# A change to a kernel

A Trainium2 kernel in raw Bass. Each change is traced through the code before it is run; then its result is given, and at the end why.

## The inputs

From the reference program:

~~~python
kernel_name = 'mk_decoder_postln_d2_seqx_r8_e0ef51'
~~~

The reference program's inputs, by name, type and shape:

~~~text
x: float32 [32, 128, 128]
ctx_768: float32 [32, 128, 96]
mask_BxS2_bf1: bool [32, 128]
mask_BxS_bk0: bool [32, 128]
L0_attn_w_rms_mix: float32 [128]
L0_attn_Wg: float32 [128, 128]
L0_attn_bg: float32 [128]
L0_attn_Wv: float32 [128, 128]
L0_attn_bv: float32 [128]
L0_attn_Wd: float32 [128, 128]
L0_attn_bd: float32 [128]
L0_attn_w_rms_attn: float32 [128]
L0_attn_Wqkv: float32 [384, 128]
L0_attn_Wo: float32 [128, 128]
L0_attn_w_rms_ffn: float32 [128]
L0_attn_Wgate: float32 [512, 128]
L0_attn_Wup: float32 [512, 128]
L0_attn_Wout: float32 [128, 512]
L0_xattn_Wq: float32 [128, 128]
L0_xattn_Wk: float32 [96, 128]
L0_xattn_Wv: float32 [96, 128]
L0_xattn_Wo: float32 [128, 128]
L0_ffn_w1: float32 [512, 128]
L0_ffn_b1: float32 [512]
L0_ffn_w2: float32 [128, 512]
L0_ffn_b2: float32 [128]
L1_attn_wq_conv: float32 [128, 1, 4]
L1_attn_bq_conv: float32 [128]
L1_attn_wk_conv: float32 [128, 1, 4]
L1_attn_bk_conv: float32 [128]
L1_attn_wv_conv: float32 [128, 1, 4]
L1_attn_bv_conv: float32 [128]
L1_attn_Wq: float32 [1024, 128]
L1_attn_bq: float32 [1024]
L1_attn_Wk: float32 [1024, 128]
L1_attn_bk: float32 [1024]
L1_attn_Wv: float32 [1024, 128]
L1_attn_bv: float32 [1024]
L1_attn_Wad: float32 [64, 128]
L1_attn_bad: float32 [64]
L1_attn_Wau: float32 [1024, 64]
L1_attn_bau: float32 [1024]
L1_attn_Wbeta: float32 [16, 128]
L1_attn_bbeta: float32 [16]
L1_attn_rms_w: float32 [16, 64]
L1_attn_Wgd: float32 [64, 128]
L1_attn_bgd: float32 [64]
L1_attn_Wgu: float32 [16, 64]
L1_attn_bgu: float32 [16]
L1_attn_Wo: float32 [128, 1024]
L1_attn_bo: float32 [128]
L1_xattn_Wq: float32 [128, 128]
L1_xattn_Wkv: float32 [256, 96]
L1_ffn_W_fc: float32 [512, 128]
L1_ffn_W_proj: float32 [128, 512]
~~~

## The kernel

This version passes the check below. Parts that the changes do not touch are left out, as marked.

~~~python
from contextlib import ExitStack
import numpy as np
import concourse.bass as bass
from concourse import mybir
F32 = mybir.dt.float32
BF16 = mybir.dt.bfloat16
U8 = mybir.dt.uint8
ALU = mybir.AluOpType
ACT = mybir.ActivationFunctionType
AX_X = mybir.AxisListType.X
P = 128
NB = 32
# ... lines 13 to 18 left out
FT = DFF // P
DK = 64
NP = H // 2
# ... lines 22 to 30 left out
    one = np.float32(1.0)
    def spikes(y):
        mem, count = np.float32(0.0), 0
        for _ in range(steps):
# ... lines 35 to 52 left out
class Part:
    def __init__(self, sem, name, pe, act, dve, pool):
        self.PE, self.AC, self.DV, self.PO = Steps(pe), Steps(act), Steps(dve), Steps(pool)
        self.pe, self.act, self.dve, self.pool, self.loaded, self.stored = (
            [sem(f"{who}_{name}{s}") for s in range(LANES)]
# ... lines 58 to 62 left out
        self.at = {n: i + 1 for i, n in enumerate(self.names)}
        self.said = [0] * LANES
    def step(self, lane, name):
        assert self.names[self.said[lane] % len(self.names)] == name, (name, self.names[self.said[lane] % len(self.names)])
        self.said[lane] += 1
        return 1
    def upto(self, it, name):
        return it * len(self.names) + (FIRST + self.at[name])
# ... lines 71 to 80 left out
def slots_of(stages, orders, tails=()):
# ... lines 82 to 90 left out
def in_rounds(eng, advance, slots):
    for it in range(ROUNDS + 1):
        for s, stage, back in slots:
            if 0 <= it - back < ROUNDS:
                advance(s, it - back, stage)
FROM_PSUM = (0, 2)
ATTENTION_STAGES = ("q", *[f"S{u}" for u in range(NU)], *[f"P{u}" for u in range(NU)], "PV", "OT", "norm", "AT")
def decoder(nc, a):
    with ExitStack() as ctx:
        def sb(name, shape, dt=F32):
            return ctx.enter_context(nc.sbuf_tensor(name, shape, dt))
        def sem(name):
            return ctx.enter_context(nc.semaphore(name))
# ... lines 104 to 106 left out
        ident = sb("ident", [P, P])
# ... lines 108 to 161 left out
        unit = sb("unit", [P, DK])
# ... lines 163 to 168 left out
        one = sb("one", [P, 1])
        class Lane:
            pass
        lane = []
        for s in range(LANES):
            n = Lane()
            n.psum = ctx.enter_context(nc.psum_tensor(f"bank{s}", [P, 4, 4 * P], F32))
# ... lines 176 to 213 left out
            n.f = buf("f", [P, P])
            n.cV = buf("cV", [P, 2, NP, DK])
            n.Qd = buf("Qd", [P, NP, P])
            n.Km = buf("Km", [P, NP, P])
# ... lines 218 to 224 stand in the diff
            n.B = n.PT[:, 2:4, :].rearrange("p a (b c) -> p (a b) c", c=P)
            n.C = n.zels[:, 0:2, :].rearrange("p a (b c) -> p (a b) c", c=P)
            n.D = n.zels[:, 2:4, :].rearrange("p a (b c) -> p (a b) c", c=P)
            n.Fm = n.cV[:, :, :, :].rearrange("p a (x b) c -> p (a x) (b c)", b=2)
# ... lines 229 to 240 stand in the diff
        pe_passed = sem("pe_waits_passed")
        pool_set = sem("pool_set")
        buffers_set = sem("buffers_set")
        LOADS = [
# ... lines 245 to 278 left out
        mm = nc.tensor.matmul
# ... lines 280 to 285 left out
        def pe_attention(pe, ph, it, s, t, project, causal, keymask, stage, warm):
# ... lines 287 to 290 left out
            if stage == f"{t}S0":
# ... lines 292 to 294 left out
                for u in range(NU):
                    rows = slice(32 * u, 32 * u + 32)
                    last = mm(b[u][:, :], n.qT[rows, :], n.Kbd[rows, 0:HU, :], start=True, stop=not masked)
                    if not masked:
                        last.then_inc(ph.pe[s], ph.PE.step(s, f"{t}S{u}"))
                for u in range(NU):
# ... lines 301 to 308 left out
                    if masked:
                        last.then_inc(ph.pe[s], ph.PE.step(s, f"{t}S{u}"))
            for u in range(NU):
                if stage == f"{t}P{u}":
# ... lines 313 to 318 left out
                    last.then_inc(ph.pe[s], ph.PE.step(s, f"{t}T{u}"))
            if stage == t + "PV":
                for u in range(NU):
                    pe.wait_ge(ph.act[s], ph.AC.upto(it, f"{t}PT{u}"))
# ... lines 323 to 332 left out
            if stage == t + "AT":
                keep_warm(b[2], warm["AT"])
                pe.wait_ge(ph.dve[s], ph.DV.upto(it, t + "out"))
                xp(b[2][:, 0:P], n.AO[:, :], ident[:, :]).then_inc(ph.pe[s], ph.PE.step(s, t + "AT"))
        def act_attention(act, ph, it, s, t, stage):
            n, b = lane[s], lane[s].bank
            if stage == t + "kv":
# ... lines 340 to 343 left out
                act.activation(n.V[:, :, 0:DH], values.rearrange("p (h d) -> p h d", h=H), ACT.Copy).then_inc(ph.act[s], ph.AC.step(s, t + "v"))
            if stage == t + "q" and t != "y":
                act.wait_ge(ph.pe[s], ph.PE.upto(it, t + "q"))
                act.activation(n.qT[:, :], b[0][:, 0:P], ACT.Copy, scale=-ATT_SCALE).then_inc(ph.act[s], ph.AC.step(s, t + "q"))
            for u in range(NU):
# ... lines 349 to 358 left out
                if stage == f"{t}P{u}":
                    act.wait_ge(ph.pe[s], ph.PE.upto(it, f"{t}T{u}"))
                    act.activation(n.PT[:, u, :], b[u][:, :], ACT.Copy).then_inc(ph.act[s], ph.AC.step(s, f"{t}PT{u}"))
            if stage == t + "PV":
                act.wait_ge(ph.pe[s], ph.PE.upto(it, f"{t}PV{NU - 1}"))
                act.activation(n.OT[:, :], b[0][:, :], ACT.Copy).then_inc(ph.act[s], ph.AC.step(s, t + "O"))
            if stage == t + "AT" and t != "y":
                act.wait_ge(ph.pe[s], ph.PE.upto(it, t + "AT"))
                act.activation(n.AOT[:, :], b[2][:, 0:P], ACT.Copy).then_inc(ph.act[s], ph.AC.step(s, t + "AT"))
        def dve_attention(dve, ph, it, s, t, stage):
            n, b = lane[s], lane[s].bank
            if stage == t + "kv":
                dve.wait_ge(ph.pe[s], ph.PE.upto(it, t + "kv"))
                dve.tensor_tensor(n.Kbd[:, 0:HU, :], b[KEYS[t]][:, 0:P].unsqueeze(1).broadcast_to([P, HU, P]),
                                  headmask[:, :].unsqueeze(2).broadcast_to([P, HU, P]), ALU.mult).then_inc(ph.dve[s], ph.DV.step(s, t + "Kbd"))
            if stage == "yq":
                dve.wait_ge(ph.pe[s], ph.PE.upto(it, "yq"))
                dve.tensor_tensor(n.qT[:, :], b[0][:, 0:P], n.qmask[:, :], ALU.mult).then_inc(ph.dve[s], ph.DV.step(s, "yq"))
            for u in range(NU):
                if stage == f"{t}S{u}":
                    dve.wait_ge(ph.pe[s], ph.PE.upto(it, f"{t}S{u}"))
# ... lines 380 to 384 left out
                    dve.tensor_tensor(n.zels[:, u, :].rearrange("p (h k) -> p h k", h=HU), scores,
                                      top.unsqueeze(2).broadcast_to([P, HU, P]), ALU.subtract).then_inc(ph.dve[s], ph.DV.step(s, f"{t}less{u}"))
            if stage == t + "norm":
                dve.wait_ge(ph.pe[s], ph.PE.upto(it, t + "OT"))
                o = b[1][:, :].rearrange("p (h c) -> p h c", h=H)
                dve.reciprocal(n.inv[:, :].unsqueeze(2), o[:, :, DH:DH + 1]).then_inc(ph.dve[s], ph.DV.step(s, t + "inv"))
                dve.wait_ge(ph.dve[s], ph.DV.upto(it, t + "inv"))
                dve.tensor_tensor(n.AO[:, :].rearrange("p (h d) -> p h d", h=H), o[:, :, 0:DH],
                                  n.inv[:, :].unsqueeze(2).broadcast_to([P, H, DH]), ALU.mult).then_inc(ph.dve[s], ph.DV.step(s, t + "out"))
        def ln_exp(act, ph, it, s, first, second, eps, mean_of=None, rstd=None):
# ... lines 395 to 400 left out
        def sigmoid(act, ph, it, s, name, cols, e=None, l=None, sg=None):
            n = lane[s]
            e, l, sg = (n.e, n.l, n.sg) if e is None else (e, l, sg)
            act.activation(l[:, cols], e[:, cols], ACT.Ln, bias=one[:, 0:1]).then_inc(ph.act[s], ph.AC.step(s, name + "L"))
            act.wait_ge(ph.act[s], ph.AC.upto(it, name + "L"))
            act.activation(sg[:, cols], l[:, cols], ACT.Exp, scale=-1.0).then_inc(ph.act[s], ph.AC.step(s, name + "S"))
# ... lines 407 to 415 left out
            [*s_act, "sAT", "sq3", "rms3l", "rms3", x_act[0], "gateE", "gateL", "gateS", "ln1sq", "ln1l", "ln1r", *x_act[1:], "xAT", "ln2sq", "ln2l", "ln2r"],
            [*s_dve, "x2", "xn3", x_dve[0], "zgate", "silu", "hidden", "ln1", "mask", *x_dve[1:], "ln2", "top", "mx"],
            ["xr"])
# ... lines 419 to 440 stand in the diff
        w1_i, w2_i = lane[0].hq[:, :].rearrange("p (t c) -> p t c", t=FT), lane[1].hq[:, :].rearrange("p (t c) -> p t c", t=FT)
        rows = lane[1].Kbd[:, 0:5, :].rearrange("p a b -> p (a b)")
        w_out_t, w_o1_t, w_xo_t = lane[1].zels[:, 0, :], lane[1].zels[:, 1:3, :].rearrange("p a c -> p (a c)"), lane[1].zels[:, 3, 0:P]
# ... lines 444 to 449 left out
        with nc.Block() as block:
            @block.sync
            def _(sp):
                sp.dma_start(w_out_t, a["w_out_t"]).then_inc(turned_loaded, 16)
                sp.dma_start(w_o1_t, a["w_o1_t"]).then_inc(turned_loaded, 16)
                sp.dma_start(w_xo_t, a["w_xo_t"]).then_inc(turned_loaded, 16)
                for dst, src in LOADS:
                    sp.dma_start(dst[0:src.shape[0]], src).then_inc(weights_loaded, 16)
                sp.dma_start(w1_r, a["w1_r"]).then_inc(weights_loaded, 16)
                sp.dma_start(w2_r.rearrange("p a b -> p (a b)"), a["w2_r"]).then_inc(weights_loaded, 16)
                sp.dma_start(rows, a["bias_rows"]).then_inc(weights_loaded, 16)
                for p in (pg, ph, qh, pf, pc):
                    for counter in (*p.pe, *p.act, *p.dve, *p.pool, *p.stored):
                        sp.sem_inc(counter, FIRST)
                sp.wait_ge(weights_loaded, 16 * (len(LOADS) + 3))
            @block.gpsimd
            def _(pool):
                for n in lane:
                    for t in (n.V, n.xpad):
                        last = pool.memset(t[tuple([slice(None)] * len(t.shape))], 0.0)
                last.then_inc(pool_set, 1)
                pool.wait_ge(pool_set, 1)
                for n in lane:
                    last = pool.memset(n.V[:, :, DH:DH + 1], 1.0)
                last.then_inc(buffers_set, 1)
                pool.wait_ge(buffers_set, 1)
            @block.tensor
            def _(pe):
                pe.wait_ge(turned_loaded, 16 * 3)
                pe.wait_ge(weights_loaded, 16 * (len(LOADS) + 3))
                banks = lane[1].bank
                for j in range(FT):
                    last = mm(banks[0][:, j * P:(j + 1) * P], w_out_t[:, j * P:(j + 1) * P], center[:, :], start=True, stop=True)
                last.then_inc(w_centred, 1)
                mm(banks[1][:, 0:P], w_xo_t, center[:, :], start=True, stop=True).then_inc(w_centred, 1)
                for p in range(NP):
                    last = mm(banks[2 + p // 4][:, p % 4 * P:(p % 4 + 1) * P], w_o1_t[:, p * P:(p + 1) * P], center[:, :], start=True, stop=True)
                last.then_inc(w_centred, 1)
                pe.wait_ge(w_ready, W_QUANTISED)
                for k, (w, bank) in enumerate(((w1_i, lane[0].bank[0]), (w2_i, lane[0].bank[1]))):
                    for j in range(FT):
                        last = xp(bank[:, 0:2 * P].bitcast(BF16)[:, j * P:(j + 1) * P], w[:, j, :], ident_bf[:, :])
                    last.then_inc(w_turned, 1)
            @block.scalar
            def _(act):
                act.wait_ge(w_centred, 1)
                act.activation(w_out[:, :, :].rearrange("p a c -> p (a c)"), lane[1].bank[0][:, :], ACT.Copy)
                act.wait_ge(w_centred, 2)
                act.activation(w_xo[:, :], lane[1].bank[1][:, 0:P], ACT.Copy)
                act.wait_ge(w_centred, 3)
                for p in range(NP):
                    last = act.activation(w_o1[:, p, :], lane[1].bank[2 + p // 4][:, p % 4 * P:(p % 4 + 1) * P], ACT.Identity, scale=rms_w[:, p:p + 1])
                last.then_inc(act_centred, 1)
                act.wait_ge(act_centred, 1)
            @block.vector
            def _(dve):
# ... lines 506 to 522 left out
                for w, ws, wi, s_w, n in ((w1_r, w1_s, w1_i, s_w1, FT), (w2_r, w2_s, w2_i, s_w2, 1)):
                    inv = lane[0].m[:, 0:n]
                    low = lane[0].m[:, 8:8 + n]
                    src = w if n == FT else w.rearrange("p t c -> p (t c)")
# ... lines 527 to 538 left out
        PE, AC, DV, PO = ph.PE, ph.AC, ph.DV, ph.PO
        pe_did, act_did, dve_did, pool_did, loaded, stored = ph.pe, ph.act, ph.dve, ph.pool, ph.loaded, ph.stored
# ... lines 541 to 552 left out
        with nc.Block() as block:
            @block.sync
            def _(sp):
                def load_context(s, it):
                    if it > 0:
                        sp.wait_ge(dve_did[s], DV.upto(it - 1, "xmax0"))
                        sp.sem_inc(waits_passed, 1)
                    sp.dma_start(lane[s].ctxT[0:CTX, :], a["ctxT"][it * LANES + s]).then_inc(loaded[s], 16)
                    sp.dma_start(lane[s].mask_u8[:, :], a["key_mask"][it * LANES + s].broadcast_to([P, P])).then_inc(loaded[s], 16)
                def store(s, it):
                    sp.wait_ge(dve_did[s], DV.upto(it, "ln2"))
                    sp.sem_inc(waits_passed, 1)
                    sp.dma_start(mid[it * LANES + s], lane[s].x2[:, :]).then_inc(stored[s], 16)
                for s in range(LANES):
                    sp.dma_start(lane[s].x0[:, :], a["xT"][s]).then_inc(pg.loaded[s], 16)
                for it in range(ROUNDS):
                    for s in range(LANES):
                        load_context(s, it)
                        if it > 0:
                            store(s, it - 1)
                for s in range(LANES):
                    store(s, ROUNDS - 1)
                for s in range(LANES):
                    sp.wait_ge(stored[s], 16 * ROUNDS + FIRST)
            @block.gpsimd
            def _(pool):
                def advance(s, it, stage):
                    n = lane[s]
                    def front(ins, name):
                        ins.then_inc(pg.pool[s], pg.PO.step(s, name))
                    def front_did(name):
                        pool.wait_ge(pg.pool[s], pg.PO.upto(it, name))
# ... lines 585 to 592 left out
                        front(pool.tensor_tensor(n.hf[:, 2 * P:3 * P], n.hf[:, 0:P], n.sgf[:, 0:P], ALU.mult), "xs")
# ... lines 594 to 597 left out
                    elif stage == "rms3":
                        pool.wait_ge(dve_did[s], DV.upto(it, "x2"))
                        pool.tensor_tensor(n.x3[:, :], n.x2[:, :], n.x0[:, :], ALU.add).then_inc(pool_did[s], PO.step(s, "xr"))
                in_rounds(pool, advance, SLOTS["pool"])
            @block.tensor
            def _(pe):
                def advance(s, it, stage):
                    n, b = lane[s], lane[s].bank
                    if stage == "rms1":
# ... lines 607 to 609 left out
                        pe.wait_ge(pg.pool[s], pg.PO.upto(it, "sq1"))
# ... lines 611 to 686 left out
            def _(act):
                act.preload_act_table_set("natural_log_exp_and_others")
                def advance(s, it, stage):
# ... lines 690 to 693 left out
                    elif stage == "gdv":
                        act.wait_ge(pg.dve[s], pg.DV.upto(it, "zv"))
                        act.activation(n.ef[:, 0:2 * P], n.zf[:, 0:2 * P], ACT.Exp, scale=-1.0).then_inc(pg.act[s], pg.AC.step(s, "gdE"))
                        act.activation(n.ef[:, 2 * P:3 * P], n.zf[:, 2 * P:3 * P], ACT.Exp, scale=-2.0).then_inc(pg.act[s], pg.AC.step(s, "vE"))
# ... lines 698 to 708 left out
                    elif stage == "ffn":
                        if it + 1 < ROUNDS:
                            act.wait_ge(pool_did[s], PO.upto(it, "xr"))
# ... lines 712 to 726 left out
            def _(dve):
                def advance(s, it, stage):
                    n, b = lane[s], lane[s].bank
                    def then(ins, name):
                        return ins.then_inc(dve_did[s], DV.step(s, name))
# ... lines 732 to 741 left out
                    elif stage == "gdvS":
                        dve.wait_ge(pg.pool[s], pg.PO.upto(it, "xs"))
# ... lines 744 to 783 left out
        with nc.Block() as block:
            @block.sync
            def _(sp):
                with sp.Fori(0, GROUNDS) as it:
                    for s, n in enumerate(lane):
                        first = sp.snap((it * LANES + s) * GROUP)
                        sp.wait_ge(qh.dve[s], qh.DV.before(it))
                        sp.sem_inc(waits_passed, 1)
                        sp.dma_start(n.h[:, :].rearrange("p (b c) -> p b c", b=GROUP), mid[bass.ds(first, GROUP)].rearrange("b p c -> p b c"))\
                            .then_inc(qh.loaded[s], 16)
                    for s, n in enumerate(lane):
                        first = sp.snap((it * LANES + s) * GROUP)
                        sp.wait_ge(qh.dve[s], qh.DV.upto(it, "xq"))
                        sp.sem_inc(waits_passed, 1)
                        sp.dma_start(xints[bass.ds(first, GROUP)].rearrange("b p c -> p b c"), n.xq[:, :, :]).then_inc(qh.stored[s], 16)
                for s in range(LANES):
                    sp.wait_ge(qh.stored[s], 16 * GROUNDS + FIRST)
            @block.gpsimd
            def _(pool):
                pool.wait_ge(in_scale, 1)
                pool.partition_all_reduce(q_in[:, 1:2], q_in[:, 0:1], P, bass.bass_isa.ReduceOp.max).then_inc(max_in, 1)
            @block.tensor
            def _(pe):
                with pe.Fori(0, GROUNDS) as it:
                    for s, n in enumerate(lane):
                        pe.wait_ge(qh.dve[s], qh.DV.upto(it, "xq"))
                        for j in range(FT):
                            last = mm(n.bank[j][:, :], w1_q[:, j, :], n.xq[:, :, :], start=True, stop=True)
                        last.then_inc(qh.pe[s], qh.PE.step(s, "h"))
            @block.vector
            def _(dve):
# ... lines 815 to 845 left out
        with nc.Block() as block:
            @block.gpsimd
            def _(pool):
                pool.wait_ge(hid_scale, 5)
                pool.partition_all_reduce(q_hid[:, 1:2], q_hid[:, 0:1], P, bass.bass_isa.ReduceOp.max).then_inc(max_hid, 1)
            @block.vector
            def _(dve):
# ... lines 853 to 871 left out
                link(dve.tensor_scalar(bias_2[:, :], bias_2[:, :], ROUND, -ROUND, ALU.add, ALU.add))
                link(dve.tensor_tensor(bias_2[:, :], bias_2[:, :], s_2[:, :], ALU.mult))
        TAILS = ("lny", "lnyv", "fc", "pj", "lnf", "lnfv")
# ... lines 875 to 888 stand in the diff
                 "lna": 1, "lnav": 0, "lngv": 1, "lny": 0, "lnyv": 0, "lnf": 0, "lnfv": 1,
                 "y": {"S": 0, "P": 0, "OT": 0, "AT": 0}}
        halves = ((0, DK), (DK, P))
        def tiles():
            for j in range(NP // 2):
                for p in (j, j + NP // 2):
                    for lo, hi in halves:
                        other = (DK - lo, P + DK - hi) if p >= NP // 2 else (lo, hi)
                        yield p, slice(lo, hi), slice(*other)
# ... lines 898 to 907 stand in the diff
            if stage == "lna":
                pe.wait_ge(pc.dve[s], pc.DV.before(it))
                pe.wait_ge(pf.dve[s], pf.DV.upto(it, "x3"))
                mm(b[1][:, 0:P], center[:, :], n.xin[:, :], start=True, stop=True).then_inc(pc.pe[s], pc.PE.step(s, "lnac"))
            elif stage == "ln" + t:
                pe.wait_ge(pc.dve[s], pc.DV.upto(it, {"y": "ys", "f": "lx"}[t]))
# ... lines 914 to 917 left out
        def act_norm(act, it, s, t, stage):
            n, b = lane[s], lane[s].bank
            if stage == "ln" + t:
                act.wait_ge(pc.pe[s], pc.PE.upto(it, "Wo1" if t == "g" else f"ln{t}c"))
# ... lines 922 to 925 left out
        with nc.Block() as block:
            @block.sync
            def _(sp):
                def load(s, q):
# ... lines 930 to 933 left out
                    sp.dma_start(n.mask_u8[:, :], a["query_mask"][q].broadcast_to([P, P])).then_inc(pc.loaded[s], 16)
# ... lines 935 to 944 left out
                        load(s, it * LANES + (LANES + s))
                        store(s, it)
                for s in range(LANES):
# ... lines 948 to 968 stand in the diff
                    n, b = lane[s], lane[s].bank
                    def act_did(name):
                        pe.wait_ge(pc.act[s], pc.AC.upto(it, name))
                    def dve_did(name):
                        pe.wait_ge(pc.dve[s], pc.DV.upto(it, name))
# ... lines 974 to 1028 left out
                    def held():
                        pe.sem_inc(pe_passed, 1)
                    def solve_out(p, at, bank, col=0, width=DK):
                        first = (p % 4) * width + col
                        return n.psum[at, bank + p // 4, first:first + DK]
# ... lines 1034 to 1042 left out
                    def values(c):
# ... lines 1044 to 1049 left out
                        last.then_inc(pc.pe[s], pc.PE.step(s, f"V{c}"))
# ... lines 1051 to 1058 left out
                    if stage == "cd":
                        dve_did("dd")
                        xp(b[0][:, 2 * P:3 * P], n.ccdd[:, 0, :], ident[:, :])
                        xp(b[0][:, 3 * P:4 * P], n.ccdd[:, 1, :], ident[:, :]).then_inc(pc.pe[s], pc.PE.step(s, "cdT"))
                    if stage == "cds":
# ... lines 1064 to 1067 left out
                        last.then_inc(pc.pe[s], pc.PE.step(s, "cds"))
                    if stage == "V0":
                        act_did("cds")
                        values(0)
                    if stage == "T0":
                        dve_did("P0")
# ... lines 1074 to 1126 stand in the diff
                            for p, src, dst in tiles():
# ... lines 1128 to 1138 stand in the diff
                        held()
                        for c in range(2):
                            for p, src, dst in tiles():
                                last = mm(solve_out(p, dst, 0, c * DK, P), n.cV[src, c, p, :], n.AT[src, p // 4, c, p % 4, :],
                                          start=(p % 4 == 0 and c == 0), stop=True, skip_group_check=True)
                        last.then_inc(pc.pe[s], pc.PE.step(s, "Oi"))
                        pe.wait_ge(pc.pe[s], pc.PE.upto(it, "Oi"))
# ... lines 1146 to 1153 left out
                    if stage == "norm1":
# ... lines 1155 to 1160 left out
                        last.then_inc(pc.pe[s], pc.PE.step(s, "mo"))
                    if stage == "bc":
# ... lines 1163 to 1167 left out
                        last.then_inc(pc.pe[s], pc.PE.step(s, "bc"))
                    if stage == "Wo1":
# ... lines 1170 to 1176 left out
                        last.then_inc(pc.pe[s], pc.PE.step(s, "Wo1"))
                    if stage == "lngv":
                        pe_norm(pe, it, s, "g", "lngv")
                    if stage[0] == "y" and stage[1:] in ("kv", *ATTENTION_STAGES):
                        def project():
# ... lines 1182 to 1186 left out
                            else:
                                keep_warm(b[3], CWARM["yq"])
                                dve_did("lng")
                                mm(b[0][:, 0:P], w_yq[:, :], n.x1[:, :], start=True, stop=True).then_inc(pc.pe[s], pc.PE.step(s, "yq"))
# ... lines 1191 to 1213 left out
            def _(act):
                def advance(s, it, stage):
                    n, b = lane[s], lane[s].bank
                    def pe_did(name):
                        act.wait_ge(pc.pe[s], pc.PE.upto(it, name))
                    def dve_did(name):
                        act.wait_ge(pc.dve[s], pc.DV.upto(it, name))
                    def act_did(name):
                        act.wait_ge(pc.act[s], pc.AC.upto(it, name))
                    def f(out, src, func, name=None, **how):
                        ins = act.activation(out, src, func, **how)
                        if name:
                            ins.then_inc(pc.act[s], pc.AC.step(s, name))
                    def quad(t, i):
                        return t[:, 4 * i:4 * i + 4, :].rearrange("p a c -> p (a c)")
                    def pairs(i):
                        return b[i][:, :].rearrange("p (a c) -> p a c", c=P)
                    def solved(first):
                        return n.psum[:, first:first + 2, 0:4 * DK].rearrange("p i (a t) -> p i a t", t=DK)
                    def by_bank(t):
                        return t.rearrange("p (i a) t -> p i a t", i=2)
# ... lines 1235 to 1288 left out
                        f(n.rk[:, :], n.ls[:, :], ACT.Exp, "rk", scale=-0.5)
                    elif stage == "cd":
                        pe_did("cdT")
                        f(n.cd[:, :, :, :], b[0][:, 2 * P:4 * P].rearrange("p (a j z) -> p a j z", a=2, j=4)[:, :, :, 0:4], ACT.Copy, "cd")
# ... lines 1293 to 1315 stand in the diff
                            f(quad(n.B, i), b[i][:, :], ACT.Square, f"sqO{i}")
                        for i in range(2):
                            f(quad(n.C, i), b[i][:, :], ACT.Copy, f"Oc{i}")
# ... lines 1319 to 1330 left out
            def _(dve):
                def advance(s, it, stage):
                    n, b = lane[s], lane[s].bank
                    def then(ins, name):
                        return ins.then_inc(pc.dve[s], pc.DV.step(s, name))
                    def pe_did(name):
                        dve.wait_ge(pc.pe[s], pc.PE.upto(it, name))
                    def act_did(name):
                        dve.wait_ge(pc.act[s], pc.AC.upto(it, name))
                    def dve_did(name):
                        dve.wait_ge(pc.dve[s], pc.DV.upto(it, name))
                    def pairs(i):
                        return b[i][:, :].rearrange("p (a c) -> p a c", c=P)
                    def solved(first):
# ... lines 1345 to 1350 stand in the diff
                        for c in range(3):
                            acc, src = n.h[:, c * P:(c + 1) * P], n.xpad[:, j:j + P]
                            if j == 0:
# ... lines 1354 to 1356 left out
                    if stage == "hq":
                        dve.wait_ge(pf.act[s], pf.AC.upto(it, "hrelu"))
                        dve.tensor_scalar(n.z, n.z, 255.0, ROUND, ALU.min, ALU.add).then_inc(pf.dve[s], pf.DV.step(s, "hq1"))
                        dve.wait_ge(pf.dve[s], pf.DV.upto(it, "hq1"))
                        dve.tensor_scalar(n.hq[:, :], n.z, ROUND, None, ALU.subtract).then_inc(pf.dve[s], pf.DV.step(s, "hq2"))
                    elif stage == "x3":
                        dve.wait_ge(pf.act[s], pf.AC.upto(it, "yb"))
                        dve.tensor_tensor(n.xin[:, :], n.AO[:, :], n.xin[:, :], ALU.add).then_inc(pf.dve[s], pf.DV.step(s, "x3"))
# ... lines 1365 to 1372 left out
                            then(dve.tensor_copy(n.qmask[:, :], n.mask_u8[:, :]), "qmask")
# ... lines 1374 to 1383 left out
                    elif stage == "alpha":
# ... lines 1385 to 1387 left out
                        for i in range(2):
                            act_did(f"aE{i}")
                            half = n.A[:, 4 * i:4 * i + 4, :]
# ... lines 1391 to 1407 left out
                        then(dve.tensor_scalar(n.t2[:, :], b[0][:, 0:2 * P], 1e-6, None, ALU.max), "t2")
                    elif stage == "Mm":
                        pe_did("M")
                        then(dve.tensor_tensor(by_bank(n.S), solved(2), mask_l[:, :].unsqueeze(1).unsqueeze(1).broadcast_to([P, 2, 4, DK]), ALU.mult), "Mm")
                    elif stage == "cd":
                        act_did("rk")
                        then(dve.scalar_tensor_tensor(n.ccdd[:, 0, :], n.gb[:, P:2 * P], 1.0, n.rk[:, :], ALU.min, ALU.mult), "cc")
                        dve_did("cc")
                        then(dve.tensor_tensor(n.ccdd[:, 1, :], n.ccdd[:, 0, :], n.rk[:, :], ALU.mult), "dd")
# ... lines 1417 to 1435 stand in the diff
                            then(dve.tensor_tensor(n.AT[:, i, :, :, :], b[2 + i][:, :].rearrange("p (c a t) -> p c a t", c=2, a=4),
                                                   mask_at[:, :].unsqueeze(1).unsqueeze(1).broadcast_to([P, 2, 4, DK]), ALU.mult), f"AT{i}")
                    elif stage == "S":
                        pe_did("S")
                        then(dve.tensor_tensor(by_bank(n.S), solved(2), by_bank(n.Fp[:, :, DK - 1:DK].broadcast_to([P, NP, DK])), ALU.mult), "S")
                    elif stage == "norm1":
                        then(dve.tensor_scalar(n.x3[:, :], x, b_o1[:, 0:1], None, ALU.add), "xs")
                        pe_did("mo")
                        then(dve.scalar_tensor_tensor(n.zs[:, 0:P], n.t2[:, 0:P], 1e-6, b[2][:, 0:P], ALU.mult, ALU.add), "ve")
# ... lines 1445 to 1453 left out
                        then(dve.tensor_tensor(n.x3[:, :], b[2][:, 0:P], n.x1[:, :], ALU.add), "ys")
                    elif stage == "fc":
                        act_did("fr")
                        then(dve.tensor_tensor(n.h[:, :], n.h[:, :], n.h[:, :], ALU.mult), "fr2")
# ... lines 1458 to 1469 left out
def layout(v):
    def t(w):
        return w.T
    def tiles(w, n):
        return w.reshape(n, P, -1).transpose(1, 0, 2)
# ... lines 1475 to 1568 left out
~~~

## The check

Each version is built for the chip and then run in the instruction-level simulator with its race detector on. The run must end, and the outputs must be finite and agree with the reference within bounds. A version can fail by a data race, a semaphore race, a deadlock, NaN or inf, wrong values, a read of memory that it has not written, or a refusal by the build. The simulator fills memory that was never written with NaN and refuses most reads of bytes that still belong to an earlier tile.

## Change 1, to the kernel above

~~~diff
--- before.py
+++ after.py
@@ -218,7 +218,7 @@
             n.Qz = buf("Qz", [P, NP, DK])
             n.Kp = buf("Kp", [P, NP, DK])
             n.KmT = buf("KmT", [P, NP, DK])
-            n.W = buf("W", [P, NP, DK])
+            n.eb = buf("eb", [P, NP, DK])
             n.S = buf("S", [P, NP, DK])
             n.z, n.e, n.l, n.sg = (n.zels[:, i, :] for i in range(4))
             n.A = n.PT[:, 0:2, :].rearrange("p a (b c) -> p (a b) c", c=P)
@@ -229,12 +229,12 @@
             n.Fp = n.Kbd[:, 0:NP, :]
             n.OT = n.h
             n.AT = n.Kbd[:, NP:2 * NP, :].rearrange("p (i c r) (q t) -> p i c (r q) t", i=2, c=2, q=2)
-            n.TI = n.A.rearrange("p (k a) (b t) -> p k (a b) t", k=2, b=2)
-            n.PT0 = n.C.rearrange("p a (k t) -> p a k t", k=2)
-            n.PT1 = n.D.rearrange("p a (k t) -> p a k t", k=2)
+            n.WTW = n.zels[:, 0:3, :].rearrange("p a b -> p (a b)").rearrange("p (h k t) -> p h k t", h=NP, k=3)
+            n.T, n.W = n.WTW[:, :, 1, :], [n.WTW[:, :, 2, :], n.WTW[:, :, 0, :]]
+            n.TT = [n.zels[:, 3, :].rearrange("p (h t) -> p h t", h=NP), n.eb[:, :, :]]
             flat = lambda t: t[:, :, :].rearrange("p a c -> p (a c)")
             n.sqf, n.rstdf, n.xnf, n.xf = n.ls, n.rk, n.f, n.xin
-            n.zf, n.ef, n.lf, n.sgf, n.hf = flat(n.S), flat(n.W), flat(n.Qz), flat(n.KmT), flat(n.Kp)
+            n.zf, n.ef, n.lf, n.sgf, n.hf = flat(n.S), flat(n.eb), flat(n.Qz), flat(n.KmT), flat(n.Kp)
             lane.append(n)
         weights_loaded = sem("weights_loaded")
         waits_passed = sem("sync_waits_passed")
@@ -419,22 +419,22 @@
         qh = Part(sem, "q", ["h"], ["none"], ["xr", "xq", "top", "mh"], ["none"])
         LEVELS = 6
         y_pe, y_act, y_dve = attention_steps("y")
-        SOLVE = (*[x for k in range(LEVELS - 1) for x in (f"X{k}", f"W{k}")], "A", f"W{LEVELS - 1}")
+        SOLVE = (*[x for k in range(LEVELS - 1) for x in (f"B{k}", f"L{k}")], "A", "W")
         norm_pe = lambda t: [f"ln{t}c", f"ln{t}v"]
         norm_act = lambda t: [f"ln{t}sq", f"ln{t}l", f"ln{t}r"]
         pf = Part(sem, "f", ["h", "y"], ["hrelu", "yb"], ["hq1", "hq2", "x3"], ["none"])
         pc = Part(sem, "c",
             [*norm_pe("a"), "mid", "al0", "al1", "gb", "cum0", "cum1", "Q0", "Q1", "K0", "K1", "ssq", "V1", "M", "cdT", "cds", "V0",
-             "T0", *[x for name in SOLVE for x in ((name, "KmT") if name == f"W{LEVELS - 2}" else (name,))], "S", "Oi", "O0", "O1", "mo", "bc", y_pe[0], "Wo1", "lngv",
+             "T0", *SOLVE, "S", "Oi", "O0", "O1", "mo", "bc", y_pe[0], "Wo1", "lngv",
              *y_pe[1:], *norm_pe("y"), "fc", "pj", *norm_pe("f")],
             [*norm_act("a"), "mE", "mL", "mS", "aE0", "aE1", "cE", "aL0", "aL1", "cL", "cS", "Fp0", "Fm0", "Fp1", "Fm1", "sqQ0", "sqQ1", "Qz1", "Qz0", "sqK0", "sqK1", "sE", "sL", "sS", "kL", "rk", "cd", "cds",
-             "T0", *[x for name in SOLVE if name != "A" for x in ((name, "KmT") if name == f"W{LEVELS - 2}" else (name,))],
+             "V", "T0", *[x for k in range(LEVELS - 1) for x in (f"B{k}", f"L{k}1", f"L{k}0")],
              "sqO0", "sqO1", "Oc0", "Oc1", "oL", "oR", y_act[0], *norm_act("g"), *[x for x in y_act[1:] if x != "yq"], *norm_act("y"), "fr", *norm_act("f")],
             ["lna", *[f"cv0{c}" for c in range(3)], "zm", *[f"cv{j}{c}" for j in (1, 2) for c in range(3)], "c4m", *[f"cv3{c}" for c in range(3)], "zc", "aM0", "aM1", "zgb", "c4",
-             "Qd0", "Qd1", "Km0", "Kp0", "Km1", "Kp1", "t2", "cc", "dd", "Mm", "P0", "cV0", "cV1", *[f"X{k}" for k in range(LEVELS - 1)],
-             "AT0", "AT1", "S", "xs", "ve", "f", "ON0", "ON1", y_dve[0], "lng", "qmask", "yq", *y_dve[1:], "ys", "lny", "fr2",
+             "Qd0", "Qd1", "Km0", "Kp0", "Km1", "Kp1", "t2", "cc", "dd", "Mm", "P0", "cV0", "cV1", *[f"L{k}{i}" for k in range(LEVELS - 1) for i in range(2)],
+             "AT0", "AT1", "W", "S", "xs", "ve", "f", "ON0", "ON1", y_dve[0], "lng", "qmask", "yq", *y_dve[1:], "ys", "lny", "fr2",
              *[f"ls{i}" for i in range(1, 6)], "lx", "lnf"],
-            [f"TI{k}" for k in range(LEVELS - 1)])
+            ["none"])
         w_raw = lane[0].Kbd[:, 0:2 * FT, :]
         w1_r, w2_r = w_raw[:, 0:FT, :], w_raw[:, FT:2 * FT, :]
         w1_s, w2_s = lane[0].PT[:, 0, :].rearrange("p (t c) -> p t c", t=FT), lane[0].PT[:, 1, :].rearrange("p (t c) -> p t c", t=FT)
@@ -875,14 +875,12 @@
         CSTAGES = ("h", "lny", "lnyv", "hr", "fc", "hq", "pj", "y", "x3", "lnf", "lnfv", "lna", "lnav", "conv", "inner", "alpha", "silu", "F", "Q", "qk", "ssq", "V1", "M", "cd", "Mm", "cds", "V0", "T0", *SOLVE, "S", "O", "norm1", "bc", "ykv", "Wo1", "lng", "lngv",
                    *["y" + x for x in ATTENTION_STAGES])
         CSLOTS = slots_of(CSTAGES, {
-            "pe": (35, "100101001010001101011011010111010101000110010000101101110101110011101010110100110101",
-                   "10101011001100101010010101100100011000"),
-            "act": (35, "100010110100001101101011010011000101010100100110011101110110111001101100110110001101",
-                   "01100011110100101011101001000001001100"),
-            "dve": (36, "000110001101011000110101101010101100100110001101011011010011101101011001101101010101",
-                   "01111001010010001011010100000001110110"),
-            "pool": (18, "111101101011001001110111000110001001101110010101110001000101010011110110101101000100",
-                   "10011100110011100100010001100000110101"),
+            "pe": (26, "101011010101110100101001100101001000101101010001011100010110000110010110111010110001",
+                   "10110110010101000110101110011001110010"),
+            "act": (26, "101101001110101011000110100010100001011011001010010010001011100110011100011011110000",
+                   "11111001010011101111001000001000011111"),
+            "dve": (25, "111110010111010010010100101001010001100100011011001001010010010110101110111001010011",
+                   "01011101100010110101001101100010110100"),
         }, TAILS)
         C_LOADS = 4
         CWARM = {"h": 0, "conv": 2, "alpha": 3, "F": 0, "norm1": 0, "bc": 0, "fc": 4, "pj": 0, "yq": 1, "Wo1": 0,
@@ -898,10 +896,6 @@
         def groups():
             order = list(tiles())
             return [order[k:k + 4] for k in range(0, len(order), 4)]
-        def with_identity(pool, it, s, k):
-            n = lane[s]
-            pool.tensor_tensor(n.TI[:, k % 2, :, :], (n.PT0, n.PT1)[k % 2][:, :, 1, :], unit[:, :].unsqueeze(1).broadcast_to([P, NP, DK]), ALU.add)\
-                .then_inc(pc.pool[s], pc.PO.step(s, f"TI{k}"))
         def pe_norm(pe, it, s, t, stage):
             n, b = lane[s], lane[s].bank
             keep_warm(b[{"lna": 2, "lnf": 2}.get(stage, 0)], CWARM[stage])
@@ -948,21 +942,6 @@
                     store(s, ROUNDS - 1)
                 for s in range(LANES):
                     sp.wait_ge(pc.stored[s], 16 * ROUNDS + FIRST)
-            @block.gpsimd
-            def _(pool):
-                def advance(s, it, stage):
-                    n = lane[s]
-                    if stage == "T0":
-                        pool.wait_ge(pc.act[s], pc.AC.upto(it, "T0"))
-                        with_identity(pool, it, s, 0)
-                    for k in range(LEVELS - 2):
-                        if stage == f"X{k}":
-                            pool.wait_ge(pc.act[s], pc.AC.upto(it, f"X{k}"))
-                            pool.wait_ge(pc.dve[s], pc.DV.upto(it, f"X{k}"))
-                            if k > 0:
-                                pool.wait_ge(pc.pe[s], pc.PE.upto(it, f"W{k - 1}"))
-                            with_identity(pool, it, s, k + 1)
-                in_rounds(pool, advance, CSLOTS["pool"])
             @block.tensor
             def _(pe):
                 def advance(s, it, stage):
@@ -1074,53 +1053,41 @@
                         held()
                         for p in range(NP):
                             for lo, hi in halves:
-                                last = mm(solve_out(p, slice(lo, hi), 2), n.PT0[lo:hi, p, 0, :], ident[lo:hi, lo:hi], start=True, stop=True)
+                                last = mm(solve_out(p, slice(lo, hi), 2), n.T[lo:hi, p, :], ident[lo:hi, lo:hi], start=True, stop=True)
                         last.then_inc(pc.pe[s], pc.PE.step(s, "T0"))
-                    for k in range(LEVELS):
-                        PT, W = (n.PT0, n.PT1)[k % 2], n.W if k > 0 else n.cV[:, 0, :, :]
-                        if stage == f"X{k}":
+                    for k in range(LEVELS - 1):
+                        TT = n.TT[k % 2]
+                        if stage == f"B{k}":
+                            act_did("T0" if k == 0 else f"L{k - 1}0")
+                            held()
+                            for p, src, dst in tiles():
+                                last = mm(solve_out(p, dst, 2), n.T[src, p, :], TT[src, p, :], start=True, stop=True)
+                            last.then_inc(pc.pe[s], pc.PE.step(s, f"B{k}"))
+                        if stage == f"L{k}":
                             if k == 0:
-                                act_did("T0")
+                                act_did("V")
+                                dve_did("cV1")
                             else:
-                                act_did(f"X{k - 1}")
-                                dve_did(f"X{k - 1}")
+                                dve_did(f"L{k - 1}1")
                             held()
-                            for group in groups():
+                            for p, src, dst in tiles():
                                 if k < LEVELS - 2:
-                                    for p, src, dst in group:
-                                        mm(solve_out(p, dst, 2, 0, P), PT[src, p, 1, :], PT[src, p, 0, :], start=True, stop=True)
-                                for p, src, dst in group:
-                                    last = mm(solve_out(p, dst, 2, DK, P), PT[src, p, 0, :], PT[src, p, 1, :], start=True, stop=True)
-                            last.then_inc(pc.pe[s], pc.PE.step(s, f"X{k}"))
-                        if stage == f"W{k}":
-                            if k == 0:
-                                dve_did("cV1")
-                            elif k < LEVELS - 1:
-                                act_did(f"W{k - 1}")
-                            else:
-                                act_did("KmT")
-                                dve_did(f"X{k - 1}")
-                            if k < LEVELS - 1:
-                                pe.wait_ge(pc.pool[s], pc.PO.upto(it, f"TI{k}"))
-                                held()
+                                    last = mm(n.psum[dst, p // 4, p % 4 * P:(p % 4 + 1) * P], TT[src, p, :], n.WTW[src, p, 1 - k % 2:3 - k % 2, :], start=True, stop=True)
+                                else:
+                                    last = mm(n.psum[dst, p // 4, p % 4 * P + DK:(p % 4 + 1) * P], TT[src, p, :], n.W[0][src, p, :], start=True, stop=True)
+                            if k == LEVELS - 2:
                                 for p, src, dst in tiles():
-                                    last = mm(solve_out(p, dst, 0), n.TI[src, k % 2, p, :], W[src, p, :], start=True, stop=True)
-                                last.then_inc(pc.pe[s], pc.PE.step(s, f"W{k}"))
-                                if k == LEVELS - 2:
-                                    for p, src, dst in tiles():
-                                        last = mm(solve_out(p, dst, 0, 4 * DK), n.Km[src, p, 0:DK], ident[src, src], start=True, stop=True)
-                                    last.then_inc(pc.pe[s], pc.PE.step(s, "KmT"))
-                                continue
-                            held()
-                            for group in groups():
-                                for p, src, dst in group:
-                                    mm(solve_out(p, dst, 0), PT[src, p, 1, :], W[src, p, :], start=True, stop=False)
-                                for p, src, dst in group:
-                                    last = mm(solve_out(p, dst, 0), ident[src, src], W[src, p, :], start=False, stop=True)
-                            last.then_inc(pc.pe[s], pc.PE.step(s, f"W{k}"))
+                                    last = mm(n.psum[dst, p // 4, p % 4 * P:p % 4 * P + DK], n.Km[src, p, 0:DK], ident[src, src], start=True, stop=True)
+                            last.then_inc(pc.pe[s], pc.PE.step(s, f"L{k}"))
+                    if stage == "W":
+                        act_did(f"L{LEVELS - 2}0")
+                        dve_did(f"L{LEVELS - 2}1")
+                        held()
+                        for p, src, dst in tiles():
+                            last = mm(n.psum[dst, p // 4, p % 4 * P:p % 4 * P + DK], n.TT[(LEVELS - 1) % 2][src, p, :], n.W[1][src, p, :], start=True, stop=True)
+                        last.then_inc(pc.pe[s], pc.PE.step(s, "W"))
                     if stage == "A":
-                        act_did(f"X{LEVELS - 2}")
-                        dve_did(f"X{LEVELS - 2}")
+                        act_did(f"B{LEVELS - 2}")
                         held()
                         for c in range(2):
                             at = slice(c * DK, (c + 1) * DK)
@@ -1128,11 +1095,10 @@
                                 last = mm(solve_out(p, dst, 2, 4 * DK * c), n.Km[src, p, at], n.Qd[src, p, at], start=True, stop=True)
                         last.then_inc(pc.pe[s], pc.PE.step(s, "A"))
                     if stage == "S":
-                        act_did(f"W{LEVELS - 1}")
-                        dve_did("AT1")
+                        dve_did("W")
                         held()
                         for p, src, dst in tiles():
-                            last = mm(solve_out(p, dst, 2), n.KmT[src, p, :], n.W[src, p, :], start=True, stop=True)
+                            last = mm(solve_out(p, dst, 2), n.KmT[src, p, :], n.W[0][src, p, :], start=True, stop=True)
                         last.then_inc(pc.pe[s], pc.PE.step(s, "S"))
                     if stage == "O":
                         dve_did("AT1")
@@ -1293,23 +1259,23 @@
                     elif stage == "cds":
                         pe_did("cds")
                         f(n.cds[:, :, :], b[0][:, 0:3 * NP].rearrange("p (a b) -> p a b", a=3), ACT.Copy, "cds")
+                    elif stage == "V0":
+                        dve_did("cV0")
+                        f(n.W[0], n.cV[:, 0, :, :], ACT.Copy, "V")
                     elif stage == "T0":
                         pe_did("T0")
-                        f(by_bank(n.PT0[:, :, 1, :]), solved(2), ACT.Copy, "T0")
-                    elif stage[0] == "X":
+                        f(by_bank(n.TT[0]), solved(2), ACT.Copy, "T0")
+                    elif stage[0] == "B":
                         k = int(stage[1:])
                         pe_did(stage)
-                        new, out = (n.PT1, n.PT0)[k % 2][:, 0:4, :, :], b[2][:, :].rearrange("p (a k t) -> p a k t", a=4, k=2)
-                        if k == LEVELS - 2:
-                            new, out = new[:, :, 1, :], out[:, :, 1, :]
-                        f(new, out, ACT.Copy, stage)
-                    elif stage == f"W{LEVELS - 2}":
-                        pe_did("KmT")
-                        f(by_bank(n.W), solved(0), ACT.Copy, stage)
-                        f(by_bank(n.KmT), n.psum[:, 0:2, 4 * DK:].rearrange("p i (a t) -> p i a t", t=DK), ACT.Copy, "KmT")
-                    elif stage[0] == "W" and stage != "Wo1":
+                        f(by_bank(n.TT[(k + 1) % 2]), solved(2), ACT.Copy, stage)
+                    elif stage[0] == "L":
+                        k = int(stage[1:])
                         pe_did(stage)
-                        f(by_bank(n.W), solved(0), ACT.Copy, stage)
+                        for i in (1, 0):
+                            if i == 0:
+                                dve_did(f"{stage}0")
+                            f((n.T if k < LEVELS - 2 else n.KmT)[:, 4 * i:4 * i + 4, :], pairs(i)[:, :, k % 2 * DK:(k % 2 + 1) * DK], ACT.Copy, f"{stage}{i}")
                     elif stage == "O":
                         for i in range(2):
                             pe_did(f"O{i}")
@@ -1345,6 +1311,16 @@
                         return n.psum[:, first:first + 2, 0:4 * DK].rearrange("p i (a t) -> p i a t", t=DK)
                     def by_bank(t):
                         return t.rearrange("p (i a) t -> p i a t", i=2)
+                    def grown(k, i, name=None):
+                        at = slice((1 - k % 2) * DK, (2 - k % 2) * DK)
+                        was, now, more = n.W[k % 2][:, 4 * i:4 * i + 4, :], n.W[1 - k % 2][:, 4 * i:4 * i + 4, :], pairs(i)[:, :, at]
+                        if i == 0:
+                            last = dve.tensor_tensor(now, more, was, ALU.add)
+                        else:
+                            dve.tensor_tensor(now[0:DK], more[0:DK], was[DK:P], ALU.add)
+                            last = dve.tensor_tensor(now[DK:P], more[DK:P], was[0:DK], ALU.add)
+                        if name:
+                            then(last, name)
                     x = n.xpad[:, 3:3 + P]
                     def taps(j):
                         dve_did("lna" if j == 0 else f"cv{j - 1}2")
@@ -1417,19 +1393,23 @@
                     elif stage == "cds":
                         act_did("cds")
                         dve_did("Mm")
-                        then(dve.tensor_tensor(n.PT0[:, :, 0, :], n.S[:, :, :], n.cds[:, 1, :].unsqueeze(2).broadcast_to([P, NP, DK]), ALU.mult), "P0")
+                        then(dve.tensor_tensor(n.T, n.S[:, :, :], n.cds[:, 1, :].unsqueeze(2).broadcast_to([P, NP, DK]), ALU.mult), "P0")
                     elif stage == "V0":
                         for c in range(2):
                             pe_did(f"V{c}")
                             then(dve.tensor_tensor(n.cV[:, c, :, :], b[c][:, :].rearrange("p (a e) -> p a e", e=DK),
                                                    n.cds[:, 2 * c, :].unsqueeze(2).broadcast_to([P, NP, DK]), ALU.mult), f"cV{c}")
-                    elif stage[0] == "X":
+                    elif stage[0] == "L":
                         k = int(stage[1:])
                         pe_did(stage)
-                        new, out = (n.PT1, n.PT0)[k % 2][:, 4:8, :, :], b[3][:, :].rearrange("p (a k t) -> p a k t", a=4, k=2)
-                        if k == LEVELS - 2:
-                            new, out = new[:, :, 1, :], out[:, :, 1, :]
-                        then(dve.tensor_copy(new, out), stage)
+                        for i in range(2):
+                            if i == 1:
+                                act_did(f"{stage}1")
+                            grown(k, i, f"{stage}{i}")
+                    elif stage == "W":
+                        pe_did("W")
+                        grown(LEVELS - 1, 0)
+                        grown(LEVELS - 1, 1, "W")
                     elif stage == "A":
                         pe_did("A")
                         for i in range(2):
~~~

### Trace

1. The hunks, in order.
   - Buffer `W` becomes `eb`, same shape. `TI`, `PT0`, `PT1` go. `WTW` covers `zels[:,0:3]`, `TT[0]` is `zels[:,3]`, `TT[1]` is `eb`, and `ef` moves to `eb`.
   - Step lists: `B{k}`, `L{k}`, `A`, `W` on PE; `V`, `T0`, `B{k}`, `L{k}1`, `L{k}0` on ACT; `L{k}0`, `L{k}1`, `AT0`, `AT1`, `W` on DVE; `none` on Pool.
   - Slot strings are new, and `"pool"` goes.
   - `with_identity` and the fifth block's Pool body go.
   - PE solve: B in banks 2-3, L and W in banks 0-1. A and S have new waits.
   - ACT: a copy `V`, then T0, B and L copies.
   - DVE: `grown`, P0 into `n.T`, and the L and W stages.

2. Shapes. `zels[:,0:3]` holds 3·512 = 1536 elements, and 8·3·64 = 1536. Slot 0 is `W[1]`, slot 1 is `T`, slot 2 is `W[0]`. `TT[0]` is 512 = 8·64. `eb` replaces a buffer of equal size, so space does not grow.

3. Do the columns agree with the slots?
   - k=0: `WTW[..., 1:3]` is T, W[0]. ACT reads columns 0:64 (T); `grown` reads 64:128, `was` = W[0], `now` = W[1].
   - k=1: `0:2` is W[1], T. ACT reads 64:128; DVE reads 0:64 and writes W[0].
   - k=4: only W[0] is multiplied, into columns 64:128. Km transposed goes to 0:64, and ACT copies 0:64 into `KmT`. DVE writes W[1].
   - Stage W: `TT[1]` with W[1] into 0:64. `grown(5)` reads 0:64 and writes W[0], which S reads. The columns agree.

4. Is the algebra the old one? A matmul computes lhsT.T @ rhs. L gives TT.T·[T, W] = T·T and T·W; B gives T.T·TT, the transpose of T·T. Adding `was` gives (I+T)·W, which the old `TI` matmul gave in one step. The levels are k=0..4 plus the last one, six as before.

5. Partition halves. `tiles()` swaps halves for p≥4, which is bank 1, i=1. `grown` with i=1 therefore adds `more[0:64]` to `was[64:128]`, and the reverse. T, TT and W swap together at each level. W swaps six times, as under the old `W0`..`W5`, and `KmT` once, as before. T0 is unswapped, as before. Each add has one PSUM and one SBUF input. The Trainium skill's VectorE page restricts two SBUF inputs in different quadrants and its PSUM page allows at most one PSUM tensor input, so neither rule is touched.

6. Can ACT and DVE meet in bank 0 or 1 during L? Both wait for PE `L{k}`. DVE reads bank 0 while ACT reads bank 1. ACT then passes `dve_did(f"{stage}0")` before bank 0, and DVE passes `act_did(f"{stage}1")` before bank 1. The crossing is closed on both sides.

7. PE writes against PSUM readers.
   - B0 waits ACT T0, the last reader of banks 2-3. B{k} waits ACT `L{k-1}0`, behind `B{k-1}` on that FIFO.
   - L0 waits DVE `cV1`, which has emptied banks 0 and 1. L{k} waits DVE `L{k-1}1`, and the preceding B{k} already waited ACT `L{k-1}0`.
   - A waits ACT B4 for banks 2-3. W waits ACT L40 and DVE L41 for banks 0-1.
   - S waits DVE `W`, which follows AT1, so banks 2-3 are free. O then reuses banks 0-1, whose last reader is that same `W`. All are ordered.

8. SBUF producers and overwrites.
   - T: DVE P0, seen by PE T0 through its wait on `P0`. TT[0]: ACT T0, awaited at B0. W[0]: ACT V, awaited at L0, with its source `cV` awaited through `cV0`.
   - L1 needs W[1] (DVE L01), T (ACT L00) and TT[1] (ACT B0, earlier on ACT). All are covered.
   - ACT `B{k}` overwrites `TT[(k+1)%2]`, last read by PE L{k-1}, which precedes B{k} on PE. ACT L overwrites T after PE `L{k}`, hence after `B{k}`.
   - `grown` overwrites the W that L{k-1} read; PE L{k} is later. `now` and `was` are different slots.

9. Does DVE read its own result too early, given the VectorE page's warning that the DRAIN does not make a read-after-write safe? `grown(k)` reads what `grown(k-1)` wrote, yet it waits for PE L{k}, which itself waited for DVE `L{k-1}1`. At the end PE `W` waited for `L41`. The unincremented first halves stand before a signalled instruction on the same strict FIFO. Closed.

10. `zels[:,2:4]` is now written at P0, V and T0 rather than first at X0. PE `ssq` precedes PE `cds`, ACT `cds` waits for that, and P0 waits for ACT `cds`. What `values(0)` reads at V0 is in left-out lines; the printed lines show no live value in zels there. After S, ACT `O` writes `n.C` only past PE `O{i}`, which follows S.

11. Removed waits. The Pool waits served only `TI`, and no printed consumer of it remains. `["none"]` for Pool matches other Parts. S reads `KmT`, written at ACT `L40`, and PE waited for that at W.

12. Step order. ACT runs V0, T0, B0, L0: `V`, `T0`, `B0`, `L01`, `L00`, matching the list and the loop `(1, 0)`. DVE runs L4, A, W, S: `L40`, `L41`, `AT0`, `AT1`, `W`, `S`, matching. PE follows SOLVE. `stage[0] == "B"` and `"L"` match no lowercase stage such as `bc` or `lna`.

13. Slot counts. CSTAGES has 28 + 12 + 8 + 13 = 61 with four units, so two lanes need 122 bits. Each new string is 84 + 38 = 122. Ones: PE 41+20, ACT 40+21, DVE 42+19, all 61. Could ACT and DVE take the two lanes' L stages in opposite orders and lock, since each now waits inside the other's stage? The parser `slots_of` is left out. The leads are 26, 26 and 25, so ACT and DVE run nearly in step, and nothing printed shows an inversion.

14. Forecast. No printed fault is found. The riskiest access is the shared reading of banks 0 and 1 by ACT and DVE in L, closed by `dve_did(f"{stage}0")` and `act_did(f"{stage}1")`. What remains is the unseen slot interleaving and left-out readers of `zels`. A pass is expected.

Verdict before the run: it passes the check (chance of passing: 84 in 100).

### Result

The version passed the check. It also gave the right result on a Trainium2 chip.

## Why change 1 passed

A near version failed with a data race:

~~~text
PsumBankConflict: PSUM bank conflict (core 0): PE WRITE(bank0) and the earlier PE WRITE(bank0) both use PSUM bank 2, partitions 64-95, and nothing orders them: the earlier instruction is PE instruction #4641 and engine PE is only synchronized with PE instructions through #4635. PSUM collision: two Tensor Engine matmuls from different row tiles (stationary operands at SBUF partitions 64 and 0, tiling mode 64x64) write the same PSUM bank quadrant (partitions 64-127 and 64-127) without ordering. The PE array runs different row tiles of one tiling mode concurrently; on trn2 this is NRT error 1004 (PSUM_COLLISION) at 4 or more fp32 columns per matmul and silently wrong sums at 1-2 columns.
[cut]
~~~

From that version to this one (the hunks that bear on the fault; 7 others are left out):

~~~diff
--- before.py
+++ after.py
@@ -1054,5 +1054,5 @@
                         for p in range(NP):
                             for lo, hi in halves:
-                                last = mm(b[2][lo:hi, p * DK:(p + 1) * DK], n.T[lo:hi, p, :], ident[lo:hi, lo:hi], start=True, stop=True)
+                                last = mm(solve_out(p, slice(lo, hi), 2), n.T[lo:hi, p, :], ident[lo:hi, lo:hi], start=True, stop=True)
                         last.then_inc(pc.pe[s], pc.PE.step(s, "T0"))
                     for k in range(LEVELS - 1):
@@ -1062,5 +1062,5 @@
                             held()
                             for p, src, dst in tiles():
-                                last = mm(b[2][dst, p * DK:(p + 1) * DK], n.T[src, p, :], TT[src, p, :], start=True, stop=True)
+                                last = mm(solve_out(p, dst, 2), n.T[src, p, :], TT[src, p, :], start=True, stop=True)
                             last.then_inc(pc.pe[s], pc.PE.step(s, f"B{k}"))
                         if stage == f"L{k}":
@@ -1262,12 +1262,12 @@
                     elif stage == "V0":
                         dve_did("cV0")
-                        f(n.W, n.cV[:, 0, :, :], ACT.Copy, "V")
+                        f(n.W[0], n.cV[:, 0, :, :], ACT.Copy, "V")
                     elif stage == "T0":
                         pe_did("T0")
-                        f(n.TT[0], b[2][:, :].rearrange("p (a t) -> p a t", t=DK), ACT.Copy, "T0")
+                        f(by_bank(n.TT[0]), solved(2), ACT.Copy, "T0")
                     elif stage[0] == "B":
                         k = int(stage[1:])
                         pe_did(stage)
-                        f(n.TT[(k + 1) % 2], b[2][:, :].rearrange("p (a t) -> p a t", t=DK), ACT.Copy, stage)
+                        f(by_bank(n.TT[(k + 1) % 2]), solved(2), ACT.Copy, stage)
                     elif stage[0] == "L":
                         k = int(stage[1:])
@@ -1312,4 +1312,14 @@
                     def by_bank(t):
                         return t.rearrange("p (i a) t -> p i a t", i=2)
+                    def grown(k, i, name=None):
+                        at = slice((1 - k % 2) * DK, (2 - k % 2) * DK)
+                        was, now, more = n.W[k % 2][:, 4 * i:4 * i + 4, :], n.W[1 - k % 2][:, 4 * i:4 * i + 4, :], pairs(i)[:, :, at]
+                        if i == 0:
+                            last = dve.tensor_tensor(now, more, was, ALU.add)
+                        else:
+                            dve.tensor_tensor(now[0:DK], more[0:DK], was[DK:P], ALU.add)
+                            last = dve.tensor_tensor(now[DK:P], more[DK:P], was[0:DK], ALU.add)
+                        if name:
+                            then(last, name)
                     x = n.xpad[:, 3:3 + P]
                     def taps(j):
~~~

The solve could most easily have broken inside one PE stage. `tiles()` issues, for j = 0, p = 0 with source 0:64 to output 0:64 and 64:128 to 64:128. It then issues p = 4 with the halves crossed, 0:64 to 64:128 and 64:128 to 0:64. Nothing waits between them.

The near version put all eight p in one bank, `b[2][dst, p * DK:(p + 1) * DK]`. Row tile 64 (p < 4) and row tile 0 (p ≥ 4) then both wrote partitions 64-127 of bank 2. The message states exactly this: stationary operands at 64 and 0, tiling mode 64x64, bank 2. It names no stage; `B{k}` is the likely one, since `T0` crosses no halves.

The passing version uses `solve_out(p, dst, 2)`, whose `bank + p // 4` puts p < 4 in bank 2 and p ≥ 4 in bank 3. Each bank and quadrant then receives one row tile only. ACT reads both through `solved(2)`. L and W split the same way by `p // 4` over banks 0 and 1.

The rule, that different row tiles may not write one bank quadrant at the same time, is in the message and in the Trainium skill's PSUM page.

`grown` also crosses partitions for i = 1, matching the crossed product. The near version has no `grown`; how it added the product to W is in hunks left out, so nothing is claimed of its sums.

The trace in hindsight. Step 5 came nearest to deciding the case: it saw that `tiles()` swaps halves for p≥4 and that `grown` crosses `was` to match. It did not ask which row tiles meet in one bank quadrant. Step 7 orders PE writes only against ACT and DVE readers, so its "All are ordered" leaves PE against PE inside `B{k}`, `L{k}` and `W` untested, and step 14 names a different access as riskiest. The counts in step 13 (61 stages, 122 bits, 61 ones each) recount correctly. Steps 10 and 13 rested on left-out lines, the other readers of `zels` and `slots_of`. The pass settles both doubts for this schedule.

To carry over. When a change moves half-array matmuls whose source and output halves differ, list row tile, tiling mode, bank and output quadrant for each unsynchronised matmul of the stage, and check that no bank quadrant receives two row tiles of one tiling mode.
